# A change to a kernel

A Trainium2 kernel in raw Bass. Each change is traced through the code before it is run; then its result is given, and at the end why.

## The inputs

The reference program's inputs, by name, type and shape:

~~~text
L0_attn_x: float32 [4, 1024, 256]
L0_attn_W_DQ: float32 [256, 64]
L0_attn_W_UQ: float32 [64, 256]
L0_attn_W_QR: float32 [64, 128]
L0_attn_W_DKV: float32 [256, 64]
L0_attn_W_UK: float32 [64, 256]
L0_attn_W_UV: float32 [64, 256]
L0_attn_W_KR: float32 [256, 8]
L0_attn_W_O: float32 [256, 256]
L0_ffn_Wg: float32 [256, 8]
L0_ffn_W1: float32 [8, 256, 512]
L0_ffn_b1: float32 [8, 512]
L0_ffn_W2: float32 [8, 512, 256]
L0_ffn_b2: float32 [8, 256]
~~~

## The kernel

This version passes the check below. Parts that the changes do not touch are left out, as marked.

~~~python
from contextlib import ExitStack
import concourse.bass as bass
import numpy as np
from concourse import mybir
ALU = mybir.AluOpType
ACT = mybir.ActivationFunctionType
AX = mybir.AxisListType
F32 = mybir.dt.float32
F32R = mybir.dt.float32r
I32 = mybir.dt.int32
U32 = mybir.dt.uint32
P = 128
B, S, D = 4, 1024, 256
HEADS, DH, DR, LAT = 16, 16, 8, 64
QUAD = 32
GROUPS = HEADS // 4
TILES = S // P
CHUNK = 512
CHUNKS = S // CHUNK
DT = D // P
QUARTER = S // 4
FIRST_CONSTS = 3
# ... lines 23 to 29 stand in the diff
EPS = 1e-5
SCALE = float(DH + DR) ** -0.5
CLIP = 80.0
EXP_LO = float(np.exp(-CLIP * SCALE))
EXP_HI = float(np.exp(CLIP * SCALE))
# ... lines 35 to 42 stand in the diff
         for kt in range(4 * c + 4) for hp in range(2)]
NU = len(UNITS)
PER_G = NU // GROUPS
C0 = 8
LAG = 6
S_SLOTS, P_SLOTS = 2, LAG + 2
# ... lines 49 to 53 left out
MASKS_BEFORE = [sum(is_diag(v) for v in range(u)) for u in range(NU + 1)]
N_MASK = MASKS_BEFORE[NU]
PLAN = dict(proj=[1, 3, 5, 6], ot=[9, 15], at=[10, 13, 18, 20],
            wo=[11, 14, 19, 21], x1t=[10, 11, 14, 16],
            lg=[12, 13, 17, 18], x_t=[19, 20, 21, 23], rk=[10],
            c_t=[14, 18], kr=[19, 20, 23], v=[10, 11, 12, 13])
# ... lines 60 to 62 left out
def misc_jobs(proj):
    jobs = {}
    def place(kind, group, positions, first=0):
        for n, i in enumerate(positions):
            assert group * PER_G + i not in jobs
            jobs[group * PER_G + i] = (kind, n + first)
    for g in range(GROUPS):
# ... lines 70 to 72 left out
    for kind, g in (("at", 0), ("wo", 0), ("x1t", 1), ("lg", 1), ("x_t", 1), ("rk", 2), ("c_t", 2), ("kr", 2),
# ... lines 74 to 76 left out
def misc_turns(jobs):
    assert len(jobs) % 2 == 0
# ... lines 79 to 84 left out
JOBS = {"proj": 16, "ot": 8, "at": 4, "wo": 4, "x1t": 4, "lg": 4, "rk": 1, "x_t": 4, "c_t": 2,
# ... lines 86 to 101 left out
class Tally:
# ... lines 103 to 111 left out
    def leave(self, iterations):
        assert self.n - self.at == self.per, f"{self.n - self.at} steps in the loop"
        self.n, self.reg = self.at + iterations * self.per, None
def layer(nc, x, w_dq, w_uq, w_qr, w_dkv, w_uk, w_uv, w_kr, w_o, wg, w1, b1, w2, b2,
          c_ident, c_sel, c_rope, c_rope_q, c_tri, c_iota, out, dbg=None):
    ctx = ExitStack()
    with ctx:
        def sem(name):
            return ctx.enter_context(nc.semaphore(name))
        psum_scope = ExitStack()
        def psum(name, shape, where=None):
            return (where or psum_scope).enter_context(nc.psum_tensor(name, shape, F32))
        x1_d = dbg[0] if dbg else nc.dram_tensor("x1_scratch", (TOKENS, D), F32).ap()
        xs_d = dbg[1] if dbg else nc.dram_tensor("expert_in_scratch", (SPARE + P, ROW), F32).ap()
        ys_d = nc.dram_tensor("expert_out_scratch", (DUMMY + TOPK * TOKENS, D), F32).ap()
        keep = ctx
        def sb(name, shape, dt=F32, where=None):
            return (where or keep).enter_context(nc.sbuf_tensor(name, shape, dt))
        ident = sb("ident", [P, P])
        iota = sb("iota", [P, MOE_TILES + 1])
        lane = iota[:, MOE_TILES:MOE_TILES + 1]
        load = sb("load", [P, TILES + 1, E])
        gate_all = sb("gate_all", [P, B, TOPK, TILES])
        table = sb("table", [P, 2, MOE_TILES], I32)
        tile_expert = sb("tile_expert", [P, MOE_TILES])
# ... lines 137 to 148 stand in the diff
        s_xin = [sem(f"x_loaded{i}") for i in range(2)]
        s_stack = [sem(f"stack_loaded{i}") for i in range(2)]
        s_z = sem("z_loaded")
        s_x1st = sem("x1_stored")
        s_scat = sem("x1_scattered")
# ... lines 154 to 158 left out
        s_qk = sem("scores_ready")
# ... lines 160 to 164 left out
        ready = {k: sem(f"{k}_in_psum") for k in JOBS}
        taken = {k: sem(f"{k}_taken") for k in JOBS}
        s_hi, s_lo = sem("high_parts_ready"), sem("low_parts_ready")
# ... lines 168 to 175 left out
        s_zero_rows, s_spare = sem("zero_rows_ready"), sem("spare_rows_zeroed")
        s_w = sem("expert_weights_loaded")
        tails_ready, tables_ready = sem("tail_rows_ready"), sem("tile_tables_ready")
        tails_zero = sem("region_tails_zeroed")
        c_tab = sem("table_chain")
# ... lines 181 to 186 stand in the diff
        wuv = sb("wuv", [P, 2, D], F32R, where=A)
        wo = sb("wo", [P, DT, D], where=A)
        wgate = sb("wgate", [P, DT, E], where=A)
        sel = sb("sel", [P, 4, P], where=A)
        tri = sb("tri", [P, 2, P], where=A)
        rope = sb("rope", [P, S], where=A)
        rope_q = sb("rope_q", [P, QUARTER], where=A)
        x_in = sb("x_in", [P, 2, 2, D], where=A)
        cq_t = sb("cq_t", [P, S], F32R, where=A)
        ckv_t = sb("ckv_t", [P, S], F32R, where=A)
        c_low = sb("c_low", [P, 2, CHUNK], F32R, where=A)
        kr_part = sb("kr_part", [P, QUARTER], where=A)
        kr = sb("kr", [P, S], where=A)
        full = sb("full", [P, 2, CHUNK], where=A)
        v_new = sb("v_new", [P, TILES, 4 * DH], where=A)
        v_aug = sb("v_aug", [P, TILES, HEADS, DH + 1], where=A)
        p_sb = sb("p_sb", [P, P_SLOTS, 2, CHUNK], where=A)
        up_whole = p_sb[:, 0].rearrange("p a (g j q) -> p a g j q", g=GROUPS, j=4)
        uv_whole = p_sb[:, 1, 0, 0:D]
        o_t = sb("o_t", [P, 2, CHUNK], where=A)
        recip = sb("recip", [P, 4, 4], where=A)
        attn = sb("attn", [P, TILES, D], where=A)
        attn_t = sb("attn_t", [P, 2, DT, 2 * P], where=A)
        z = sb("z", [P, TILES, ROW], where=A)
# ... lines 211 to 215 left out
        NT = MOE_TILES
        EXPERT, READ = range(2)
        cmp = piece(0, NT, E)
        over = piece(NT * E, E, TOKENS // P)
        tile_u, tile_r, t128 = (piece(NT * E + E * TOKENS // P + i * NT, NT) for i in range(3))
        n_tiles, ends, row_shift = (piece(NT * E + E * TOKENS // P + 3 * NT + i * E, E) for i in range(3))
# ... lines 222 to 253 left out
        with nc.Block() as block:
            @block.sync
            def _(sp):
# ... lines 257 to 268 left out
                def x_in_load(b, m):
                    sp.wait_ge(ready["x_t"], b * 4 + m - 1)
                    sp.nop(nofuse=True)
                    sp.dma_start(x_in[:, m % 2], x_tiles[b * 4 + m]).then_inc(s_xin[m % 2], 16)
                def stack(b, g):
                    sp.wait_ge(s_lo, (b * GROUPS + g + 1) * 4)
                    sp.nop(nofuse=True)
                    if not (isinstance(b, int) and b * GROUPS + g < 2):
                        sp.wait_ge(s_qk, (b * GROUPS + g - 1) * PER_G)
                    for j in range(4):
                        for r in range(4):
                            q_part, k_part = r // 2, 2 + r % 2
                            sp.dma_start(stacks[QUAD * r:QUAD * (r + 1), g % 2, j].bitcast(F32),
                                         home[QUAD * j:QUAD * (j + 1), q_part:k_part + 1:k_part - q_part, :].bitcast(F32)
                                         ).then_inc(s_stack[j // 2], 16)
# ... lines 284 to 290 left out
                def body(b, late, nxt):
# ... lines 292 to 307 left out
                    if late:
                        sp.wait_ge(s_x1, 8 * b)
                        sp.nop(nofuse=True)
# ... lines 311 to 335 left out
                assert n == FIRST_CONSTS + PROLOGUE_CONSTS + LATER_CONSTS
                stack_latents(0, 1)
                stack(0, 0)
                body(0, False, True)
                with sp.Fori(1, B - 1) as b:
                    body(b, True, True)
                body(B - 1, True, False)
# ... lines 343 to 357 stand in the diff
                sp.dma_start(x1_batch[B - 1], z[:, :, 0:D]).then_inc(s_x1st, 16)
                sp.wait_ge(s_zero_rows, 1)
                sp.dma_start(xs_d[SPARE:SPARE + P, :], zero_rows).then_inc(s_spare, 16)
                sp.wait_ge(tails_ready, 1)
                for e in range(E):
                    row = sp.value_load(tail_row[0:1, e:e + 1], min_val=0, max_val=SPARE - P)
                    sp.dma_start(xs_d[bass.ds(row, P), :], zero_rows).then_inc(tails_zero, 16)
                sp.wait_ge(tails_zero, 16 * E)
                sp.wait_ge(s_spare, 16)
                sp.wait_ge(s_w, 16 * WEIGHT_LOADS)
# ... lines 368 to 370 left out
            def _(pe):
                last = {}
                def job(kind, n, b, sequence=None):
                    misc = bank_for(kind, n, sequence)
                    key = -1 - sequence if isinstance(sequence, int) else sequence.index((kind, n)) % (2 * S_SLOTS)
# ... lines 376 to 378 left out
                    if kind == "x_t":
                        pe.wait_ge(s_xin[n % 2], (b * 2 + n // 2 + 1) * 16)
                        for dt in range(DT):
                            for t in range(2):
                                mm = nc.tensor.transpose(misc[:, (dt * 2 + t) * P:(dt * 2 + t + 1) * P],
                                                         x_in[:, n % 2, t, dt * P:(dt + 1) * P], ident[:])
                    elif kind == "c_t":
                        pe.wait_ge(taken["x_t"], b * 4 + 2 * n + 2)
                        for dt in range(DT):
                            mm = nc.tensor.matmul(misc, wdown[:, dt, :], x_t[:, dt, n * CHUNK:(n + 1) * CHUNK],
                                                  start=dt == 0, stop=dt == DT - 1)
                    elif kind == "kr" and n == 0:
                        pe.wait_ge(taken["x_t"], b * 4 + 4)
                        for j in range(4):
                            for dt in range(DT):
                                mm = nc.tensor.matmul(misc[QUAD * j:QUAD * (j + 1), 0:QUARTER], wkr[:, dt, :],
                                                      x_t[:, dt, j * QUARTER:(j + 1) * QUARTER],
                                                      start=dt == 0, stop=dt == DT - 1)
                    elif kind == "kr":
                        pe.wait_ge(taken["kr"], b * 3 + 1)
                        for i in range(2):
                            mm = nc.tensor.matmul(misc[:, i * QUARTER:(i + 1) * QUARTER],
                                                  sel[:, 2 * (n - 1) + i, :], kr_part[:], start=True, stop=True)
                    elif kind == "v":
                        pe.wait_ge(s_cst[n // 2], (b + 1) * 32)
                        for t in range(2):
                            kt = 2 * n + t
                            for half in range(2):
                                mm = nc.tensor.matmul(misc[:, t * D:(t + 1) * D], ckv_t[:, kt * P:(kt + 1) * P],
                                                      wuv[:, half, :], start=half == 0, stop=half == 1)
                    elif kind == "proj":
                        g, c, is_k = n // 4, (n % 4) // 2, n % 2
                        pe.wait_ge(s_cst[c], (b + 1) * 32)
                        for half in range(2):
                            mm = nc.tensor.matmul(misc, wup[:, is_k, half, g].rearrange("p j d -> p (j d)"),
                                                  (ckv_t if is_k else cq_t)[:, c * CHUNK:(c + 1) * CHUNK],
                                                  start=half == 0, stop=half == 1)
                    elif kind == "ot":
                        pe.wait_ge(s_acc, b * 8 + n + 1)
                        for i in range(4):
                            mm = nc.tensor.transpose(misc[:, i * P:(i + 1) * P],
                                                     o_t[:, n % 2, i * P:(i + 1) * P], ident[:])
                    elif kind == "at":
                        pe.wait_ge(taken["ot"], b * 8 + (7 if n < 2 else 8))
                        for dt in range(DT):
                            for t in range(2):
                                mm = nc.tensor.transpose(misc[:, (dt * 2 + t) * P:(dt * 2 + t + 1) * P],
                                                         attn[:, 2 * n + t, dt * P:(dt + 1) * P], ident[:])
                    elif kind == "wo":
                        pe.wait_ge(taken["at"], b * 4 + n + 1)
                        for t in range(2):
                            for dt in range(DT):
                                mm = nc.tensor.matmul(misc[:, t * D:(t + 1) * D],
                                                      attn_t[:, n % 2, dt, t * P:(t + 1) * P], wo[:, dt, :],
                                                      start=dt == 0, stop=dt == DT - 1)
                    elif kind == "x1t":
                        pe.wait_ge(s_x1, b * 8 + 2 * n + 2)
                        for dt in range(DT):
                            for t in range(2):
                                mm = nc.tensor.transpose(misc[:, (dt * 2 + t) * P:(dt * 2 + t + 1) * P],
                                                         z[:, 2 * n + t, dt * P:(dt + 1) * P], ident[:])
                    elif kind == "lg":
                        pe.wait_ge(taken["x1t"], b * 4 + n + 1)
                        for t in range(2):
                            for dt in range(DT):
                                mm = nc.tensor.matmul(misc[:, t * E:(t + 1) * E],
                                                      attn_t[:, n % 2, dt, t * P:(t + 1) * P], wgate[:, dt, :],
                                                      start=dt == 0, stop=dt == DT - 1)
                    elif kind == "rk":
# ... lines 448 to 450 left out
                        for a in range(2):
                            mm = nc.tensor.matmul(misc[:, a * tn * E:(a + 1) * tn * E], tri[:, a, :],
                                                  hots[:, span(h), :].rearrange("p t e -> p (t e)"),
                                                  start=True, stop=True)
                    mm.then_inc(ready[kind], 1)
                def qk(b, u):
                    g, c, kt, hp = UNITS[u]
                    o = offset_in_chunk(c, kt)
                    if u % PER_G < 2:
                        pe.wait_ge(s_stack[hp], (b * GROUPS + g + 1) * STACK_DMAS * 16)
                    if not (isinstance(b, int) and b == 0 and u < S_SLOTS):
                        pe.wait_ge(s_exp, b * NU + u - S_SLOTS + 1)
                    for a in range(2):
                        j = 2 * hp + a
                        mm = nc.tensor.matmul(scores[:, u % S_SLOTS, a, o:CHUNK],
# ... lines 466 to 468 left out
                    mm.then_inc(s_qk, 1)
                def pv(b, u):
# ... lines 471 to 480 left out
                    else:
                        pe.wait_ge(s_clip, b * NU + u + 2)
                    for j in range(4):
                        mm = nc.tensor.matmul(acc[QUAD * j:QUAD * j + DH + 1, (2 * g + c) % 2, o:CHUNK],
# ... lines 485 to 487 left out
                    mm.then_inc(s_pv, 1)
# ... lines 489 to 537 left out
                pe.wait_ge(s_exp, B * NU)
# ... lines 539 to 544 left out
            def _(act):
                def exp(b, u):
                    _, c, kt, _ = UNITS[u]
                    o = offset_in_chunk(c, kt)
                    act.wait_ge(s_qk, b * NU + u + 1)
                    if not (isinstance(b, int) and b == 0 and u < P_SLOTS):
                        act.wait_ge(s_pv, b * (NU // 2) + (u - P_SLOTS) // 2 + 1)
                    nc.scalar.activation(p_sb[:, u % P_SLOTS, :, o:CHUNK], scores[:, u % S_SLOTS, :, o:CHUNK],
                                         ACT.Exp, scale=SCALE).then_inc(s_exp, 1)
                def evac(kind, n, b, sequence=None):
                    act.wait_ge(ready[kind], b * JOBS[kind] + n + 1)
                    misc = bank_for(kind, n, sequence)
                    m2 = misc.rearrange("p (a n) -> p a n", a=2)
                    if kind == "x_t":
                        if not (isinstance(b, int) and b == 0):
                            act.wait_ge(ready["kr"], b * 3)
                        to = x_t[:, :, n * 2 * P:(n + 1) * 2 * P]
                    elif kind == "c_t":
                        if not (isinstance(b, int) and b == 0):
                            act.wait_ge(ready["proj"], b * 16)
                            act.wait_ge(ready["v"], b * 4)
                        for to, rows in ((cq_t, slice(0, LAT)), (ckv_t, slice(LAT, P))):
                            nc.scalar.copy(to[rows, n * CHUNK:(n + 1) * CHUNK], misc[rows]).then_inc(s_chi, 1)
                        return
                    elif kind == "v":
                        if not (isinstance(b, int) and b == 0):
                            act.wait_ge(s_vcopy, b)
                            act.wait_ge(s_pv, (b - 1) * (NU // 2) + (GROUPS - 1) * PER_G // 2)
# ... lines 573 to 576 left out
                    elif kind == "at":
                        if n >= 2:
                            act.wait_ge(ready["wo"], b * 4 + n - 1)
                        else:
                            act.wait_ge(ready["ot"], b * 8 + 7)
                        to = attn_t[:, n % 2, :, :]
                    elif kind == "x1t":
                        if n >= 2:
                            act.wait_ge(ready["lg"], b * 4 + n - 1)
                        to = attn_t[:, n % 2, :, :]
                    nc.scalar.copy(to, m2).then_inc(taken[kind], 1)
                def acc_out(b, n):
                    units = PER_G * (n // 2) + (C0 if n % 2 == 0 else PER_G)
                    act.wait_ge(s_pv, (b * NU + units) // 2 if isinstance(b, int) else b * (NU // 2) + units // 2)
                    if not (isinstance(b, int) and b == 0 and n < 2):
                        act.wait_ge(ready["ot"], b * 8 + n - 1)
# ... lines 593 to 632 left out
            def _(dve):
                main, late_t = Tally(), Tally()
                def evac(kind, n, b, sequence=None):
                    dve.wait_ge(ready[kind], b * JOBS[kind] + n + 1)
# ... lines 637 to 649 left out
                    elif kind == "kr":
                        nc.vector.tensor_copy(kr[:, (n - 1) * CHUNK:n * CHUNK], misc).then_inc(taken[kind], 1)
                    elif kind == "proj":
# ... lines 653 to 656 left out
                        if is_k:
                            dve.wait_ge(taken["kr"], b * 3 + c + 2)
                            nc.vector.tensor_tensor(full[:, 1, :], misc, kr[:, cs], ALU.add).then_inc(taken[kind], 1)
                        else:
                            nc.vector.tensor_tensor(full[:, 0, :], misc, rope[:, cs], ALU.mult).then_inc(taken[kind], 1)
                        if n % 4 == 0 and not (isinstance(b, int) and b * 4 + g == 0):
                            for i in range(2):
                                dve.wait_ge(s_stack[i], (b * GROUPS + g) * STACK_DMAS * 16)
                        dve.wait_ge(taken[kind], b * 16 + n + 1)
                        nc.vector.tensor_copy(home[:, 2 * is_k, cs], full[:, is_k, :]).then_inc(s_hi, 1)
                    elif kind == "ot":
                        g, c = n // 2, n % 2
                        m4 = misc.rearrange("p (i j r) -> p i j r", i=4, j=4)
                        if not (isinstance(b, int) and b == 0):
                            dve.wait_ge(ready["at"], (b - 1) * 4 + 2 * c + 2)
# ... lines 672 to 677 left out
                    elif kind == "wo":
                        dve.wait_ge(s_z, (b + 1) * 16)
                        zz = z[:, 2 * n:2 * n + 2, 0:D]
                        nc.vector.tensor_tensor(zz, m2, zz, ALU.add).then_inc(taken[kind], 1)
# ... lines 682 to 701 left out
                def largest(b, h=None):
                    ts, tiles = span(h), tiles_of(h)
                    dve.wait_ge(taken["lg"], part(b, h, 4))
                    if not (isinstance(b, int) and b == 0):
                        dve.wait_ge(s_eexp, b)
                        dve.wait_ge(ready["rk"], b)
# ... lines 708 to 717 left out
                def experts_of(b, h=None, before=0):
# ... lines 719 to 730 left out
                    nc.vector.tensor_tensor(hots[:, ts], hot[:, 0, ts], hot[:, 1, ts], ALU.add).then_inc(s_hot, 1)
# ... lines 732 to 766 left out
                def clip(b, u):
                    _, c, kt, _ = UNITS[u]
                    o = offset_in_chunk(c, kt)
                    dve.wait_ge(s_exp, b * NU + u + 1)
                    pp = p_sb[:, u % P_SLOTS, :, o:CHUNK]
                    nc.vector.tensor_scalar(pp, pp, EXP_LO, EXP_HI, ALU.max, ALU.min).then_inc(s_clip, 1)
                def v_place(b):
                    if not (isinstance(b, int) and b == 0):
                        dve.wait_ge(s_pv, b * (NU // 2))
# ... lines 776 to 819 left out
                def tables():
# ... lines 821 to 827 left out
                    nc.vector.tensor_tensor(tail_row[:], counts, row_shift, ALU.add).then_inc(tails_ready, 1)
# ... lines 829 to 854 left out
                    nc.vector.tensor_tensor(table[:, READ, :], tile_r, t128, ALU.subtract).then_inc(tables_ready, 1)
# ... lines 856 to 865 left out
                up = up_whole.rearrange("p a g j q -> p a (g j q)")
                nc.vector.tensor_copy(wup[:, :, 0].rearrange("p a g j q -> p a (g j q)"), up).then_inc(c_main, 1)
# ... lines 868 to 881 left out
                nc.vector.tensor_scalar(token[:].rearrange("p t o -> p (t o)"), iota[:, 0:TILES], float(P),
                                        float(DUMMY + TOKENS - S), ALU.mult, ALU.add).then_inc(c_main, 1)
                dve.wait_ge(c_main, main.next())
                nc.vector.tensor_scalar(token[:].rearrange("p t o -> p (t o)"),
                                        token[:].rearrange("p t o -> p (t o)"), lane, None, ALU.add).then_inc(c_main, 1)
# ... lines 887 to 919 left out
            def _(pool):
                chain = Tally()
                def low_part(b, n):
# ... lines 923 to 925 left out
                    nc.gpsimd.tensor_tensor(home[:, 2 * is_k + 1, cs], full[:, is_k, :],
                                            home[:, 2 * is_k, cs].bitcast(F32), ALU.subtract).then_inc(s_lo, 1)
                def mask(b, u):
                    _, c, kt, _ = UNITS[u]
                    o = offset_in_chunk(c, kt)
                    pool.wait_ge(s_clip, b * NU + u + 1)
# ... lines 932 to 935 left out
                def rstd_of(b, h=None):
# ... lines 937 to 939 left out
                    nc.gpsimd.tensor_scalar(rstd[:, ts], mv[:, ts, 1:2], EPS, None, ALU.add).then_inc(c_pool, 1)
# ... lines 941 to 951 left out
                def body(b, late, nxt):
                    jobs = EDGE_JOBS if isinstance(b, int) else LOOP_JOBS
                    turns = misc_turns(jobs)
                    for u in range(NU):
                        if u in jobs and jobs[u][0] == "proj":
                            n = jobs[u][1]
                            if u < 3 * PER_G:
                                low_part(b, (u // PER_G + 1) * 4 + n)
# ... lines 960 to 975 left out
                with pool.Fori(1, B - 1) as b:
# ... lines 977 to 981 left out
                    rstd_of(B - 1, h)
                for h in range(2):
                    for n in range(h * TILES, (h + 1) * TILES):
                        scatter(B - 1, n, h)
# ... lines 986 to 994 stand in the diff
        c_dest = sem("destination_chain")
        s_res = sem("residuals_loaded")
        rows = sb("rows", [P, 2, TOPK, TILES, D])
# ... lines 998 to 1019 stand in the diff
                def load_rows(n, slot, first=False):
                    row = sp.value_load(table[0:1, READ, bass.ds(n, 1)], min_val=0, max_val=SPARE)
                    if not first:
                        sp.wait_ge(s_xsT_ps, n - 1)
# ... lines 1024 to 1039 stand in the diff
                    pe.wait_ge(s_xs[slot], 16 * (n // 2 + 1) if isinstance(n, int) else (n - slot) * 8 + 16)
                    if not first:
                        pe.wait_ge(s_xsT, n - 1)
                    for dt in range(DT):
# ... lines 1044 to 1066 stand in the diff
                    if not first:
                        pe.wait_ge(s_y, n - 1)
                    for f in range(FT):
# ... lines 1070 to 1093 stand in the diff
                    act.wait_ge(s_xsT_ps, n + 1)
                    if not first:
# ... lines 1096 to 1134 stand in the diff
                    if not first:
                        dve.wait_ge(s_yst[slot], (n - slot) * 8)
                    dve.wait_ge(c_dest, 2 * n + 2)
# ... lines 1138 to 1158 stand in the diff
                    pool.wait_ge(s_y, n + 1)
                    pool.wait_ge(s_dest, n + 1)
                    pool.nop(nofuse=True)
                    nc.gpsimd.indirect_dma_start(
                        out=ys_d, out_offset=bass.IndirectOffsetOnAxis(ap=dest[:, slot], axis=0),
                        in_=y[:, slot, :], in_offset=None).then_inc(s_yst[slot], 16)
# ... lines 1165 to 1172 stand in the diff
        s_sum = sem("sums_ready")
        s_st = sem("final_stats_ready")
        s_rs = sem("final_rstd_ready")
        s_o = sem("out_ready")
        s_ost = sem("out_stored")
        c_fin, c_fp = sem("final_chain"), sem("final_pool_chain")
        F = ExitStack()
        gate_cur = sb("gate_cur", [P, 2, TOPK, TILES], where=F)
# ... lines 1181 to 1187 left out
        ys_batch = ys_d[DUMMY:DUMMY + TOPK * TOKENS, :].rearrange("(k b t p) d -> k b p t d", k=TOPK, b=B, p=P)
        FREE = 2 * TILES
        def batch_rows(b):
            return res[:].rearrange("p b t d -> p (b t) d")[:, bass.ds(b * TILES, TILES), :]
        def half(hf):
            return slice(hf * HALF, (hf + 1) * HALF)
        with nc.Block() as block:
            @block.sync
            def _(sp):
                def load(b):
                    i = b % 2
                    for hf in range(2):
                        if b >= 2:
                            sp.wait_ge(s_sum, (b - 2) * TILES + (hf + 1) * HALF)
                        for k in range(TOPK):
# ... lines 1203 to 1208 left out
            def _(act):
                with act.Fori(0, B // 2) as pair:
                    for i in range(2):
                        b = 2 * pair + i
                        for hf in range(2):
                            act.wait_ge(s_rs, b * 2 + hf + 1)
                            for t in range(hf * HALF, (hf + 1) * HALF):
                                nc.scalar.activation(batch_rows(b)[:, t, :], batch_rows(b)[:, t, :], ACT.Identity,
                                                     bias=shift[:, i, t, :], scale=frs[:, i, t, :]).then_inc(s_o, 1)
                            act.wait_ge(s_o, FREE + b * TILES + (hf + 1) * HALF)
                            act.nop(nofuse=True)
                            act.dma_start(out_pairs[i, pair, :, half(hf), :], batch_rows(b)[:, half(hf), :]
                                          ).then_inc(s_ost, 16)
            @block.gpsimd
            def _(pool):
# ... lines 1224 to 1226 left out
                with pool.Fori(0, B // 2) as pair:
                    chain.enter(pair, 0, 12)
                    for i in range(2):
                        for hf in range(2):
                            ts = half(hf)
                            pool.wait_ge(s_st, (2 * pair + i) * TILES + (hf + 1) * HALF)
                            pool.nop(nofuse=True)
                            nc.gpsimd.tensor_scalar(frs[:, i, ts], fmv[:, i, ts, 1:2], EPS, None, ALU.add
# ... lines 1235 to 1239 left out
                            pool.nop(nofuse=True)
# ... lines 1241 to 1243 left out
                            pool.nop(nofuse=True)
                            nc.gpsimd.tensor_tensor(shift[:, i, ts], shift[:, i, ts], frs[:, i, ts], ALU.mult
                                                    ).then_inc(s_rs, 1)
                chain.leave(B // 2)
# ... lines 1248 to 1254 stand in the diff
                    for k, signal in enumerate((c_fin, s_sum)):
                        for t in tiles:
                            nc.vector.scalar_tensor_tensor(
                                batch_rows(b)[:, t, :], rows[:, i, k, t, :], gate_cur[:, i, k, t:t + 1],
                                batch_rows(b)[:, t, :],
                                ALU.mult, ALU.add).then_inc(signal, 1)
# ... lines 1261 to 1265 left out
                    dve.nop(nofuse=True)
# ... lines 1267 to 1270 left out
                    dve.nop(nofuse=True)
                    for t in tiles:
                        nc.vector.bn_aggr(fmv[:, i, t, :], fst[:, i, t, :]).then_inc(s_st, 1)
                with dve.Fori(0, B // 2) as pair:
                    steps.enter(pair, 0, 4 * TILES)
                    for i in range(2):
                        b = 2 * pair + i
# ... lines 1278 to 1285 left out
def constants():
    ident = np.eye(P, dtype=np.float32)
# ... lines 1288 to 1324 left out
~~~

## The check

Each version is built for the chip and then run in the instruction-level simulator with its race detector on. The run must end, and the outputs must be finite and agree with the reference within bounds. A version can fail by a data race, a semaphore race, a deadlock, NaN or inf, wrong values, a read of memory that it has not written, or a refusal by the build. The simulator fills memory that was never written with NaN and refuses most reads of bytes that still belong to an earlier tile. The race detector takes semaphore waits and drains, with what follows from them, as order. Queue order serves between TensorE's matmuls and transposes, except in the row-tile case below; on another engine it does not order a compute instruction's write after an earlier compute instruction's read, whatever the distance. It also counts as data races, when nothing orders them, two engines on one PSUM bank and 32-partition quadrant, reads included; two matmuls from different row tiles of one tiling mode into one bank and quadrant; and two Pool instructions in which different Q7 cores both read or both write the same 16 partitions, the cores being counted from each operand's start partition. A wait on an engine's compute instruction covers its earlier compute instructions. Most reads of SBUF or PSUM bytes last written under another tensor's name are refused, padding included.

## Change 1, to the kernel above

~~~diff
--- before.py
+++ after.py
@@ -23,7 +23,7 @@
 PROLOGUE_CONSTS = 12
 LATER_CONSTS = 4
 DVE_MAIN_STEPS, DVE_LATE_STEPS = 8, 48
-WEIGHT_LOADS = 2 * 8 + 2
+WEIGHT_LOADS = 8 + 2
 STACK_DMAS = 8
 E, TOPK, HID = 8, 2, 512
 FT = HID // P
@@ -35,8 +35,9 @@
 TOKENS = B * S
 REGION = TOKENS + P
 SPARE = E * REGION
-MOE_TILES = (TOKENS * TOPK + E * (P - 1)) // P + 1
-assert MOE_TILES % 2 == 0
+MOE_TILES = (TOKENS * TOPK + E * (P - 1)) // P
+W1_SLOTS = 4
+LOOP_START, LOOP_END = 4, (MOE_TILES - 2) // W1_SLOTS * W1_SLOTS
 ROW = D + 2
 DUMMY = 2 * P
 UNITS = [(g, c, kt, hp) for g in range(GROUPS) for c in range(CHUNKS)
@@ -137,12 +138,13 @@
         tail_row = sb("tail_row", [P, E], I32)
         with ExitStack() as operands:
             stacks = sb("stacks", [P, 2, 4, 2, S], F32R, where=operands)
-            home = sb("home", [P, 4, S], F32R, where=operands)
-            x_t = sb("x_t", [P, DT, S], where=operands)
-        w1_sb = sb("w1_sb", [P, E, DT, HID])
         w2_sb = sb("w2_sb", [P, E, FT, D])
-        b1_sb = sb("b1_sb", [P, E, HID])
+        b1_rows = sb("b1_rows", [E * FT, P])
         b2_sb = sb("b2_sb", [P, E, D])
+        w1_sb = sb("w1_sb", [P, W1_SLOTS, DT, HID])
+        xs = sb("xs", [P, 2, ROW])
+        xs_t = sb("xs_t", [P, 2, DT, P])
+        h_t = sb("h_t", [P, 2, FT, P])
         s_first = sem("first_constants_loaded")
         s_const = sem("prologue_constants_loaded")
         s_later = sem("later_constants_loaded")
@@ -181,6 +183,8 @@
         c_main, c_late, c_pool = sem("dve_chain"), sem("dve_chain_late"), sem("pool_chain")
         attn_scope = ExitStack()
         A = attn_scope
+        home = sb("home", [P, 4, S], F32R, where=A)
+        x_t = sb("x_t", [P, DT, S], where=A)
         wdown = sb("wdown", [P, DT, P], where=A)
         wup = sb("wup", [P, 2, 2, GROUPS, 4, QUAD], F32R, where=A)
         wkr = sb("wkr", [P, DT, QUAD], where=A)
@@ -343,15 +347,9 @@
                 sp.wait_ge(s_x1st, 16 * (B - 1))
                 sp.wait_ge(s_scat, 256 * (B - 1))
                 sp.dma_start(z[:, :, 0:D], x_batch[B - 1]).then_inc(s_z, 16)
-                sp.wait_ge(s_qk, (B - 1) * NU + 3 * PER_G)
-                for e in range(E):
-                    sp.dma_start(w1_sb[:, e], w1[e].rearrange("(t p) n -> p t n", p=P)).then_inc(s_w, 16)
-                sp.wait_ge(ready["kr"], 3 * B)
+                sp.wait_ge(s_qk, B * NU)
                 sp.dma_start(b2_sb[:], b2.partition_broadcast(P)).then_inc(s_w, 16)
-                for i in range(2):
-                    sp.wait_ge(s_stack[i], B * GROUPS * STACK_DMAS * 16)
-                sp.dma_start(b1_sb[:], b1.partition_broadcast(P)).then_inc(s_w, 16)
-                sp.wait_ge(s_qk, B * NU)
+                sp.dma_start(b1_rows[:], b1.rearrange("e (f p) -> (e f) p", p=P)).then_inc(s_w, 16)
                 for e in range(E):
                     sp.dma_start(w2_sb[:, e], w2[e].rearrange("(t p) n -> p t n", p=P)).then_inc(s_w, 16)
                 sp.wait_ge(s_x1, 8 * B)
@@ -986,9 +984,10 @@
         psum_scope.close()
         attn_scope.close()
         s_xs = [sem(f"rows_loaded{i}") for i in range(2)]
+        s_w1 = [sem(f"up_weights_loaded{i}") for i in range(W1_SLOTS)]
+        s_bias_ps, s_bias = sem("bias_t_in_psum"), sem("bias_t_ready")
         s_xsT_ps, s_xsT = sem("rows_t_in_psum"), sem("rows_t_ready")
-        s_h_ps, s_h = sem("hidden_in_psum"), sem("hidden_ready")
-        s_hT_ps, s_hT = sem("hidden_t_in_psum"), sem("hidden_t_ready")
+        s_h_ps, s_hT = sem("hidden_t_in_psum"), sem("hidden_t_ready")
         s_y_ps, s_y = sem("expert_out_in_psum"), sem("expert_out_ready")
         s_yst = [sem(f"expert_out_stored{i}") for i in range(2)]
         s_dest = sem("destinations_ready")
@@ -998,22 +997,18 @@
         res = sb("res", [P, B, TILES, D])
         moe_scope = ExitStack()
         M = moe_scope
-        xs = sb("xs", [P, 2, ROW], where=M)
+        b1_t = sb("b1_t", [P, E * FT], where=M)
         mine = sb("mine", [P, 2, 1], where=M)
         destf = sb("destf", [P, MOE_TILES], where=M)
         dest = sb("dest", [P, 2, 1], U32, where=M)
         dummy = sb("padding_rows", [P, 2, 1], where=M)
-        xs_t = sb("xs_t", [P, 2, DT, P], where=M)
-        h = sb("h", [P, 2, HID], where=M)
-        h_t = sb("h_t", [P, 2, FT, P], where=M)
         y = sb("y", [P, 2, D], where=M)
         ps_x = [psum(f"ps_x{i}", [P, CHUNK], M) for i in range(2)]
         ps_h = [psum(f"ps_h{i}", [P, CHUNK], M) for i in range(2)]
-        ps_t = [psum(f"ps_t{i}", [P, CHUNK], M) for i in range(2)]
         ps_y = [psum(f"ps_y{i}", [P, CHUNK], M) for i in range(2)]
-        LOOP_END = MOE_TILES - 2
-        assert B * TILES < MOE_TILES // 2
+        ps_b = psum("ps_b", [P, CHUNK], M)
         x1_tiles = x1_d.rearrange("(n p) d -> n p d", p=P)
+        w1_experts = w1.rearrange("e (t p) n -> e p t n", p=P)
         with nc.Block() as block:
             @block.sync
             def _(sp):
@@ -1024,16 +1019,31 @@
                         sp.wait_ge(c_dest, 2 * n - 2)
                     sp.nop(nofuse=True)
                     sp.dma_start(xs[:, slot, :], xs_d[bass.ds(row, P), :]).then_inc(s_xs[slot], 16)
+                def load_up(n, slot, first=False):
+                    e = sp.value_load(table[0:1, EXPERT, bass.ds(n, 1)], min_val=0, max_val=E - 1)
+                    if not first:
+                        sp.wait_ge(s_h_ps, n - W1_SLOTS + 1)
+                    sp.nop(nofuse=True)
+                    sp.dma_start(w1_sb[:, slot], w1_experts[bass.ds(e, 1)].rearrange("o p t n -> p (o t) n")
+                                 ).then_inc(s_w1[slot], 16)
                 load_rows(0, 0, True)
+                load_up(0, 0, True)
                 load_rows(1, 1, True)
-                with sp.Fori(1, B * TILES + 1) as pair:
-                    load_rows(2 * pair, 0)
-                    load_rows(2 * pair + 1, 1)
-                    sp.dma_start(res[:].rearrange("p b t d -> p (b t) d")[:, bass.ds(pair - 1, 1), :],
-                                 x1_tiles[bass.ds(pair - 1, 1)].rearrange("n p d -> p n d")).then_inc(s_res, 16)
-                with sp.Fori(B * TILES + 1, MOE_TILES // 2) as pair:
-                    load_rows(2 * pair, 0)
-                    load_rows(2 * pair + 1, 1)
+                for n in range(1, W1_SLOTS):
+                    load_up(n, n, True)
+                for n in range(2, LOOP_START):
+                    load_rows(n, n % 2)
+                    load_up(n + 2, (n + 2) % W1_SLOTS)
+                with sp.Fori(LOOP_START // W1_SLOTS, LOOP_END // W1_SLOTS) as four:
+                    for k in range(W1_SLOTS):
+                        load_rows(W1_SLOTS * four + k, k % 2)
+                        load_up(W1_SLOTS * four + k + 2, (k + 2) % W1_SLOTS)
+                    sp.dma_start(res[:].rearrange("p b t d -> p (b t) d")[:, bass.ds(2 * four - 2, 2), :],
+                                 x1_tiles[bass.ds(2 * four - 2, 2)].rearrange("n p d -> p n d")).then_inc(s_res, 16)
+                for n in range(LOOP_END, MOE_TILES):
+                    load_rows(n, n % 2)
+                    if n + 2 < MOE_TILES:
+                        load_up(n + 2, (n + 2) % W1_SLOTS)
             @block.tensor
             def _(pe):
                 def rows_t(n, slot, first=False):
@@ -1044,23 +1054,17 @@
                         mm = nc.tensor.transpose(ps_x[slot][:, dt * P:(dt + 1) * P],
                                                  xs[:, slot, dt * P:(dt + 1) * P], ident[:])
                     mm.then_inc(s_xsT_ps, 1)
-                def up(n, slot, first=False):
-                    e = pe.value_load(table[0:1, EXPERT, bass.ds(n, 1)], min_val=0, max_val=E - 1)
+                def up(n, slot, held, loads, first=False):
                     pe.wait_ge(s_xsT, n + 1)
-                    if not first:
-                        pe.wait_ge(s_h, n - 1)
-                    for dt in range(DT):
-                        mm = nc.tensor.matmul(ps_h[slot][:, :], xs_t[:, slot, dt, :], w1_sb[:, e, dt, :],
-                                              start=dt == 0, stop=dt == DT - 1)
-                    mm.then_inc(s_h_ps, 1)
-                def hidden_t(n, slot, first=False):
-                    pe.wait_ge(s_h, n + 1)
+                    pe.wait_ge(s_w1[held], 16 * loads)
                     if not first:
                         pe.wait_ge(s_hT, n - 1)
                     for f in range(FT):
-                        mm = nc.tensor.transpose(ps_t[slot][:, f * P:(f + 1) * P],
-                                                 h[:, slot, f * P:(f + 1) * P], ident[:])
-                    mm.then_inc(s_hT_ps, 1)
+                        for dt in range(DT):
+                            mm = nc.tensor.matmul(ps_h[slot][:, f * P:(f + 1) * P],
+                                                  w1_sb[:, held, dt, f * P:(f + 1) * P], xs_t[:, slot, dt, :],
+                                                  start=dt == 0, stop=dt == DT - 1)
+                    mm.then_inc(s_h_ps, 1)
                 def down(n, slot, first=False):
                     e = pe.value_load(table[0:1, EXPERT, bass.ds(n, 1)], min_val=0, max_val=E - 1)
                     pe.wait_ge(s_hT, n + 1)
@@ -1070,24 +1074,23 @@
                         mm = nc.tensor.matmul(ps_y[slot][:, 0:D], h_t[:, slot, f, :], w2_sb[:, e, f, :],
                                               start=f == 0, stop=f == FT - 1)
                     mm.then_inc(s_y_ps, 1)
+                nc.tensor.transpose(ps_b[:, 0:E * FT], b1_rows[:], ident[0:E * FT, 0:E * FT]).then_inc(s_bias_ps, 1)
                 rows_t(0, 0, True)
-                def turn(n, slot):
+                def turn(n, k, loads):
                     static = isinstance(n, int)
+                    if not static or n + 1 < MOE_TILES:
+                        rows_t(n + 1, (k + 1) % 2, static and n < 1)
                     if not static or n < MOE_TILES:
-                        up(n, slot, static and n < 2)
-                    if not static or 1 <= n <= MOE_TILES:
-                        hidden_t(n - 1, 1 - slot, static and n < 3)
-                    if not static or n + 1 < MOE_TILES:
-                        rows_t(n + 1, 1 - slot, static and n < 1)
-                    if not static or n >= 2:
-                        down(n - 2, slot, static and n < 4)
-                for n in range(4):
-                    turn(n, n % 2)
-                with pe.Fori(2, LOOP_END // 2) as pair:
-                    for k in range(2):
-                        turn(2 * pair + k, k)
-                for n in range(LOOP_END, MOE_TILES + 2):
-                    turn(n, n % 2)
+                        up(n, k % 2, k % W1_SLOTS, loads, static and n < 2)
+                    if not static or n >= 1:
+                        down(n - 1, (k + 1) % 2, static and n < 3)
+                for n in range(LOOP_START):
+                    turn(n, n, 1)
+                with pe.Fori(LOOP_START // W1_SLOTS, LOOP_END // W1_SLOTS) as four:
+                    for k in range(W1_SLOTS):
+                        turn(W1_SLOTS * four + k, k, four + 1)
+                for n in range(LOOP_END, MOE_TILES + 1):
+                    turn(n, n, n // W1_SLOTS + 1)
             @block.scalar
             def _(act):
                 def rows_out(n, slot, first=False):
@@ -1096,39 +1099,37 @@
                         act.wait_ge(s_h_ps, n - 1)
                     nc.scalar.copy(xs_t[:, slot].rearrange("p t n -> p (t n)"), ps_x[slot][:, 0:D]).then_inc(s_xsT, 1)
                 def relu_out(n, slot, first=False):
-                    act.wait_ge(s_hT_ps, n + 1)
+                    e = act.value_load(table[0:1, EXPERT, bass.ds(n, 1)], min_val=0, max_val=E - 1)
+                    act.wait_ge(s_h_ps, n + 1)
                     if not first:
                         act.wait_ge(s_y_ps, n - 1)
-                    nc.scalar.activation(h_t[:, slot].rearrange("p t n -> p (t n)"), ps_t[slot][:, :],
-                                         ACT.Relu).then_inc(s_hT, 1)
+                    for f in range(FT):
+                        out = nc.scalar.activation(h_t[:, slot, f, :], ps_h[slot][:, f * P:(f + 1) * P], ACT.Relu,
+                                                   bias=b1_t[:, bass.ds(e * FT + f, 1)])
+                    out.then_inc(s_hT, 1)
                 rows_out(0, 0, True)
-                rows_out(1, 1, True)
-                relu_out(0, 0, True)
-                rows_out(2, 0)
-                relu_out(1, 1, True)
-                rows_out(3, 1)
-                with act.Fori(1, LOOP_END // 2) as pair:
-                    for k in range(2):
-                        n = 2 * pair
-                        relu_out(n + k, k)
-                        rows_out(n + k + 2, k)
-                for n in range(MOE_TILES - 2, MOE_TILES):
-                    relu_out(n, n % 2)
+                act.wait_ge(s_bias, 1)
+                def turn(n, k):
+                    static = isinstance(n, int)
+                    if not static or n + 1 < MOE_TILES:
+                        rows_out(n + 1, (k + 1) % 2, static and n < 1)
+                    relu_out(n, k % 2, static and n < 2)
+                for n in range(LOOP_START):
+                    turn(n, n)
+                with act.Fori(LOOP_START // W1_SLOTS, LOOP_END // W1_SLOTS) as four:
+                    for k in range(W1_SLOTS):
+                        turn(W1_SLOTS * four + k, k)
+                for n in range(LOOP_END, MOE_TILES):
+                    turn(n, n)
             @block.vector
             def _(dve):
-                def hidden(n, slot, first=False):
-                    e = dve.value_load(table[0:1, EXPERT, bass.ds(n, 1)], min_val=0, max_val=E - 1)
-                    dve.wait_ge(s_h_ps, n + 1)
-                    if not first:
-                        dve.wait_ge(s_hT_ps, n - 1)
-                    static = isinstance(n, int)
-                    dve.wait_ge(s_xs[slot], 16 * (n // 2 + 1) if static else (n - slot) * 8 + 16)
+                def destinations(n, slot):
+                    dve.wait_ge(s_xs[slot], 16 * (n // 2 + 1) if isinstance(n, int) else (n - slot) * 8 + 16)
                     nc.vector.tensor_tensor(mine[:, slot], xs[:, slot, D + 1:D + 2],
                                             tile_expert[:, bass.ds(n, 1)], ALU.is_equal).then_inc(c_dest, 1)
                     dve.wait_ge(c_dest, 2 * n + 1)
                     nc.vector.scalar_tensor_tensor(destf[:, bass.ds(n, 1)], mine[:, slot], float(-TOKENS),
                                                    xs[:, slot, D:D + 1], ALU.mult, ALU.add).then_inc(c_dest, 1)
-                    nc.vector.tensor_tensor(h[:, slot, :], ps_h[slot][:, :], b1_sb[:, e, :], ALU.add).then_inc(s_h, 1)
                 def expert_out(n, slot, first=False):
                     e = dve.value_load(table[0:1, EXPERT, bass.ds(n, 1)], min_val=0, max_val=E - 1)
                     dve.wait_ge(s_y_ps, n + 1)
@@ -1138,21 +1139,23 @@
                     nc.vector.tensor_tensor(dest[:, slot], destf[:, bass.ds(n, 1)], dummy[:, slot],
                                             ALU.max).then_inc(s_dest, 1)
                     nc.vector.tensor_tensor(y[:, slot, :], ps_y[slot][:, 0:D], b2_sb[:, e, :], ALU.add).then_inc(s_y, 1)
+                dve.wait_ge(s_bias_ps, 1)
+                nc.vector.tensor_copy(b1_t[:], ps_b[:, 0:E * FT]).then_inc(s_bias, 1)
                 for slot in range(2):
                     nc.vector.tensor_scalar(dummy[:, slot], lane, float(slot * P), None, ALU.add)
-                hidden(0, 0, True)
-                hidden(1, 1, True)
-                hidden(2, 0)
-                expert_out(0, 0, True)
-                hidden(3, 1)
-                expert_out(1, 1, True)
-                with dve.Fori(2, MOE_TILES // 2) as pair:
-                    for k in range(2):
-                        n = 2 * pair
-                        hidden(n + k, k)
-                        expert_out(n + k - 2, k)
-                for n in range(MOE_TILES - 2, MOE_TILES):
-                    expert_out(n, n % 2)
+                def turn(n, k):
+                    static = isinstance(n, int)
+                    if not static or n < MOE_TILES:
+                        destinations(n, k % 2)
+                    if not static or n >= 1:
+                        expert_out(n - 1, (k + 1) % 2, static and n < 3)
+                for n in range(LOOP_START):
+                    turn(n, n)
+                with dve.Fori(LOOP_START // W1_SLOTS, LOOP_END // W1_SLOTS) as four:
+                    for k in range(W1_SLOTS):
+                        turn(W1_SLOTS * four + k, k)
+                for n in range(LOOP_END, MOE_TILES + 1):
+                    turn(n, n)
             @block.gpsimd
             def _(pool):
                 def store_rows(n, slot):
@@ -1165,8 +1168,10 @@
                 with pool.Fori(0, MOE_TILES // 2) as pair:
                     store_rows(2 * pair, 0)
                     store_rows(2 * pair + 1, 1)
+                for n in range(MOE_TILES // 2 * 2, MOE_TILES):
+                    store_rows(n, n % 2)
                 for slot in range(2):
-                    pool.wait_ge(s_yst[slot], 8 * MOE_TILES)
+                    pool.wait_ge(s_yst[slot], 16 * ((MOE_TILES + 1 - slot) // 2))
         moe_scope.close()
         s_rows = [[sem(f"rows_loaded{i}{hf}") for hf in range(2)] for i in range(2)]
         s_gate = sem("batch_gates_ready")
@@ -1248,7 +1253,7 @@
             @block.vector
             def _(dve):
                 steps = Tally()
-                dve.wait_ge(s_res, 16 * B * TILES)
+                dve.wait_ge(s_res, 8 * B * TILES)
                 def sum_half(b, i, hf):
                     tiles = range(hf * HALF, (hf + 1) * HALF)
                     dve.wait_ge(s_rows[i][hf], (b - i) * 16 + 32)
~~~

### Trace

1. Hunks in order.
 - WEIGHT_LOADS goes from 18 to 10.
 - MOE_TILES goes from 72 to 71; W1_SLOTS = 4, LOOP_START = 4 and LOOP_END = 69//4*4 = 68 are new.
 - `home` and `x_t` move from `operands` to scope A. The space over `stacks` now holds w2_sb, b1_rows, b2_sb, a four-slot w1_sb, xs, xs_t and h_t.
 - The end of SP's first block drops the w1 loads and several waits; b1 loads as 32 rows.
 - Semaphores s_w1[4], s_bias_ps and s_bias appear; s_h and s_hT_ps go. PSUM ps_t goes, ps_b comes.
 - SP streams w1 per tile; PE computes the hidden layer already transposed; ACT adds the bias in its Relu; DVE splits `hidden` into `destinations`; Pool gets an odd tail; the s_res target halves.

2. Is 71 tiles enough? The sum of ceil(c/128) over 8 experts with total 8192 is at most (8192+1016)/128 = 71.9, so 71. Tile pieces scale by NT, and `lane` is column MOE_TILES of `iota`. The host side of c_iota is left out, so its width is not visible.

3. Space, in bytes per partition. `stacks` is 2*4*2*1024*4 = 65536. The overlay is 32768+512+8192+16384+2064+2048+4096 = 66064, which spills 528 past it. With home 16384 and x_t 8192 the sum is 90640, against 90112 before (both sides were 88 KiB). The narrower table, iota and tile_expert give back 16, so growth is about 512. Printed tensors before the change: 2244 of small ones, 90112, and 115648 in A (p_sb 32768, v_aug 8704, z 8256 and so on) = 208004. Usable space is about 212,800, leaving about 4,800 for the left-out lines 211 to 215 and 222 to 253 before the change and about 4,300 now. Those lines cannot be counted, so a small build risk stays open.

4. Overlay in block 1. Does w2_sb get written over live `stacks`? SP has `sp.wait_ge(s_qk, B * NU)` before b2, b1 and w2. Each group's first two qk units wait for s_stack[0] and s_stack[1], so the stack DMAs landed and PE's last read is done. The removed waits on `ready["kr"]` and s_stack guarded x_t and home, which no longer lie under weights. s_w receives 1+1+8 = 10 loads and SP waits 16*10. w1_sb, xs, xs_t and h_t are first written in the second block.

5. b1 path. `b1.rearrange("e (f p) -> (e f) p")` fills all of [32,128]. The transpose takes b1_rows [32,128] with ident[0:32,0:32] and writes ps_b[128,0:32]: column e*4+f, partition p holds b1[e, f*128+p]. DVE waits s_bias_ps and copies to b1_t; ACT waits s_bias before any relu. PSUM holds 2+2+2+1 = 7 banks, and ps_b shares none, so its K = 32 row tile meets no other write.

6. SP trips.
 - Prologue: rows 0, up 0, rows 1, up 1 to 3; then rows 2 with up 4 (slot 0, waits s_h_ps ≥ 1) and rows 3 with up 5 (slot 1, ≥ 2).
 - Loop four = 1..16 covers rows 4..67 and up 6..69, for example n=9 loads up 11 into slot 3 after s_h_ps ≥ 8, i.e. up(7) done.
 - Tail: rows 68 to 70, up 70 into slot 2. Every tile is loaded once.
 - res: four = 1 loads rows 0,1 and four = 16 loads 30,31; 16 DMAs give 256 = 8*32.
 - The merge (o t) is regular, since expert stride 131072 = 2*65536, and the shape is [128,2,512] on both sides.

7. PE counts. up(n) waits `s_w1[held], 16 * loads`: n=3 wants 16; in the loop 16*(four+1), for n=9 48 (tiles 1, 5, 9); n=70 wants 16*18, and slot 2 has tiles 2..70, 18 loads. rows_t(n+1) waits s_xs at (n'-slot)*8+16: n'=10 gives 96 = six loads. Its ps_x bank is free after s_xsT ≥ n'-1. ps_h is free after s_hT ≥ n-1, set when the last Relu of tile n-2 finished; a wait covers ACT's three earlier ones. Turn 71 does only down(70, 0).

8. Could `start` of one f damage another f in the same ps_h bank? Per the Trainium skill's PSUM page, first_mm clears has_written bits over the 2 KiB bank, not data. Each f runs dt=0 and dt=1 before the next f begins, so no open group loses its bits. The product w1.T @ xs_t is [hidden, token], which is the layout `down` needs as its stationary operand.

9. ACT: rows_out(n+1) waits s_h_ps ≥ n, so up(n-1) has finished with that xs_t slot. relu_out(n) waits s_y_ps ≥ n-1, so down(n-2) has read h_t. These chains also order the rewrites on ACT against its own older writes. The bias is a [128,1] slice of b1_t at e*4+f, a legal per-partition pointer operand; PSUM input and SBUF output are allowed.

10. DVE: does a rewrite of mine[slot] pass an unfinished read? Turn n-1 runs expert_out(n-2), which waits c_dest ≥ 2n-2, the read of tile n-2; destinations(n) follows. For n=2 that wait is c_dest ≥ 2 in turn 1. load_rows(n) waits the same 2n-2 plus s_xsT_ps ≥ n-1 before overwriting xs. expert_out(n) waits s_yst at (n-slot)*8: n=9 gives 64, four odd stores (1, 3, 5, 7).

11. Deadlock? PE turn n begins with rows_t(n+1), needing xs n+1, which needs destinations(n-1). DVE issues that in turn n-1 behind expert_out(n-3), whose down(n-3) is in PE turn n-2. SP before load_rows(n+1) waits only for up(n-2). Then up(n) needs rows_out(n), issued by ACT before relu_out(n-1), and down(n-1) needs relu_out(n-1), which needs up(n-1). No cycle, also at n=0, where tile 1 is loaded without waits.

12. Pool: loop 0..34 stores tiles 0..69, the tail stores 70 in slot 0. The final waits are 16*36 and 16*35, matching 36 even and 35 odd tiles.

13. Register use: SP now issues about 22 value_loads in this block against 6 printed before, and ACT gains its first. The Trainium skill does not say how many registers an engine has. It remains a build question only.

14. Forecast: no race, wrong count or wrong operand was found. The riskiest new access is the w1_sb slot rewrite by load_up, closed by `sp.wait_ge(s_h_ps, n - W1_SLOTS + 1)`. The remaining doubts are the 512 bytes of growth under a limit whose other terms are partly unseen, and the registers; both would be build refusals. The version is expected to pass.

Verdict before the run: it passes the check (chance of passing: 79 in 100).

### Result

The version passed the check. It also gave the right result on a Trainium2 chip.

## Why change 1 passed

A near version failed with a data race:

~~~text
RaceCondition: Single-core race (core 0)
WRITE(home) without proper synchronization with prior op READ(ckv_t) which is PE instruction #34, but this WRITE is only synchronized with PE instructions through #30.
Prior Instruction I-650 :  PE Matmult out=[dt.float32@scores_set+512:[[2048, 128], [1, 512]]] in=[dt.float32r@ckv_t_set:[[1024, 128], [1, 512]], dt.float32r@wup_set+1536:[[2048, 128], [1, 128]]] start_tensor_calc=False stop_tensor_calc=True tile_size=(128, 128) tile_position=(0, 0)  update:S[proj_in_psum]++1
[cut]
~~~

From that version to this one (the hunks that bear on the fault; one other is left out):

~~~diff
--- before.py
+++ after.py
@@ -139,9 +139,11 @@
         with ExitStack() as operands:
             stacks = sb("stacks", [P, 2, 4, 2, S], F32R, where=operands)
-            home = sb("home", [P, 4, S], F32R, where=operands)
-            x_t = sb("x_t", [P, DT, S], where=operands)
         w2_sb = sb("w2_sb", [P, E, FT, D])
         b1_rows = sb("b1_rows", [E * FT, P])
         b2_sb = sb("b2_sb", [P, E, D])
+        w1_sb = sb("w1_sb", [P, W1_SLOTS, DT, HID])
+        xs = sb("xs", [P, 2, ROW])
+        xs_t = sb("xs_t", [P, 2, DT, P])
+        h_t = sb("h_t", [P, 2, FT, P])
         s_first = sem("first_constants_loaded")
         s_const = sem("prologue_constants_loaded")
@@ -182,4 +184,6 @@
         attn_scope = ExitStack()
         A = attn_scope
+        home = sb("home", [P, 4, S], F32R, where=A)
+        x_t = sb("x_t", [P, DT, S], where=A)
         wdown = sb("wdown", [P, DT, P], where=A)
         wup = sb("wup", [P, 2, 2, GROUPS, 4, QUAD], F32R, where=A)
@@ -998,13 +998,9 @@
         moe_scope = ExitStack()
         M = moe_scope
-        w1_sb = sb("w1_sb", [P, W1_SLOTS, DT, HID], where=M)
         b1_t = sb("b1_t", [P, E * FT], where=M)
-        xs = sb("xs", [P, 2, ROW], where=M)
         mine = sb("mine", [P, 2, 1], where=M)
         destf = sb("destf", [P, MOE_TILES], where=M)
         dest = sb("dest", [P, 2, 1], U32, where=M)
         dummy = sb("padding_rows", [P, 2, 1], where=M)
-        xs_t = sb("xs_t", [P, 2, DT, P], where=M)
-        h_t = sb("h_t", [P, 2, FT, P], where=M)
         y = sb("y", [P, 2, D], where=M)
         ps_x = [psum(f"ps_x{i}", [P, CHUNK], M) for i in range(2)]
~~~

The easiest place to break is the placement of the attention tensors behind the freed `operands` scope. `stacks` is live in the first block until its last qk matmul and takes 65536 bytes a partition. After the scope closes, the next names reuse its bytes. Here w2_sb 32768, b1_rows 512, b2_sb 8192, w1_sb 16384, xs 2064, xs_t 2048 and h_t 4096 make 66064, so scope A begins at least 528 bytes past `stacks`. `home` and `x_t`, now opened with `where=A`, have bytes of their own there. xs, xs_t, h_t and w1_sb are written only in the second block; w2_sb, b1_rows and b2_sb only after `sp.wait_ge(s_qk, B * NU)`.

The near version put only w2_sb, b1_rows and b2_sb, 41472 bytes, over an operand scope of 90112. With names placed in order without gaps, `ckv_t` falls at 71488 to 75584 and `home` at 65536 to 81920. The message names that pair: WRITE(home) against PE's READ(ckv_t), synchronized only through #30 while the read is #34. No wait was written between them, since by name they are different tensors. The kernel before this change was safe because its weights filled exactly 90112. The deciding rule, reuse of a closed scope's bytes, is read from the code and fits the message; the addresses themselves are not printed.

The trace in hindsight. The forecast was right, but its reasons close the main risk only in part. Step 3 has the deciding sum, 66064 against 65536, "which spills 528 past it", and uses it only for space; step 4 clears the weights over `stacks`. No step asks whether scope A starts beyond the live `stacks`, and the last step ranks the w1_sb rewrite as riskiest instead.

Step 11 is false in "waits only for up(n-2)": ahead of load_rows(n+1), load_rows(n) also waits s_xsT_ps ≥ n-1 and c_dest ≥ 2n-2. These are earlier events, so no cycle follows. The other tile, load and wait counts recount correctly.

The result settles the doubts of steps 3 and 13: space and registers sufficed. Step 2 left the host's c_iota open.

To carry over. When tensors are moved between scopes that reuse a closed scope's bytes, add up both sides and check that whatever is allocated after the overlay starts past every freed tensor still in use.
